# GNN kernel: per-step scale factors staged through fixed columns under a new semaphore, and several waits re-placed inside loop bodies

A Trainium2 kernel in raw Bass, reviewed for correctness before it was run.

## The reference

~~~python
import numpy as np
import jax
import jax.numpy as jnp
def _softmax(x, axis=-1):
    return jax.nn.softmax(x, axis=axis)
def _gelu(x):
    return jax.nn.gelu(x, approximate=True)
def _silu(x):
    return jax.nn.silu(x)
def _sigmoid(x):
    return jax.nn.sigmoid(x)
def _layernorm(x, axis=-1, eps=1e-05):
    m = jnp.mean(x, axis=axis, keepdims=True)
    v = jnp.var(x, axis=axis, keepdims=True)
    return (x - m) / jnp.sqrt(v + eps)
def _scatter_add(tgt, idx, src, axis=0):
    return tgt.at[idx].add(src)
def _segment_sum(src, seg, n):
    return jax.ops.segment_sum(src, seg, n)
kernel_name = 'mk_gnn_preln_d2_gnn_r32_714f70'
def setup_inputs(seed: int=0):
    np.random.seed(seed)
    _w = jnp.asarray
    def _rec_inputs():
        import jax
        import jax.numpy as jnp
        _gk = jax.random.key(seed)
        x = -0.000202 + 1 * jax.random.normal(jax.random.fold_in(_gk, 1), (3125, 128), jnp.float32)
        _s = jax.random.randint(jax.random.fold_in(_gk, 2), (25000,), 0, 3125, jnp.int32)
        _d = jax.random.randint(jax.random.fold_in(_gk, 3), (25000,), 0, 3125, jnp.int32)
        _loop = jnp.arange(3125, dtype=jnp.int32)
        src = jnp.concatenate([_s, _d, _loop])
        dst = jnp.concatenate([_d, _s, _loop])
        _o = jnp.argsort(dst, stable=True)
        src = src[_o]
        dst = dst[_o]
        return (x, src, dst)
    x, src, dst = _rec_inputs()
    def _L0_gnn_setup():
        import jax, jax.numpy as jnp
        import numpy as np
        N_NODES = 50000
        N_EDGES = 25000
        IN_DIM = 128
        HID = 128
        TIME = 6.0
        STEPS = 12
        key = jax.random.key(seed)
        ks = jax.random.split(key, 8)
        gat_out = jax.random.normal(ks[0], (N_NODES, IN_DIM), dtype=jnp.float32)
        edge_index = jax.random.randint(ks[1], (2, N_EDGES), 0, N_NODES, dtype=jnp.int64)
        W_in = jax.random.normal(ks[2], (IN_DIM, HID), dtype=jnp.float32) * (1.0 / np.sqrt(IN_DIM))
        b_in = jnp.zeros((HID,), dtype=jnp.float32)
        W1 = jax.random.normal(ks[3], (HID, 2 * HID), dtype=jnp.float32) * (1.0 / np.sqrt(HID))
        b1 = jnp.zeros((2 * HID,), dtype=jnp.float32)
        W2 = jax.random.normal(ks[4], (2 * HID, HID), dtype=jnp.float32) * (1.0 / np.sqrt(2 * HID))
        b2 = jnp.zeros((HID,), dtype=jnp.float32)
        clearance = jnp.full((1,), 0.1, dtype=jnp.float32)
        return {'gat_out': gat_out, 'edge_index': edge_index, 'W_in': W_in, 'b_in': b_in, 'W1': W1, 'b1': b1, 'W2': W2, 'b2': b2, 'clearance': clearance}
    _L0_gnn_all = _L0_gnn_setup()
    _L0_gnn_in = {k: v for k, v in _L0_gnn_all.items() if k in ('W_in', 'b_in', 'W1', 'b1', 'W2', 'b2', 'clearance')}
    del _L0_gnn_all
    def _L1_gnn_setup():
        import jax, jax.numpy as jnp
        import numpy as np
        N_NODES = 50000
        N_EDGES = 25000
        D_IN = 128
        D_HID = 128
        D_OUT = 128
        def gcn_conv(x, src, dst, W, b):
            N = x.shape[0]
            h = x @ W
            deg = jnp.zeros((N,), h.dtype).at[dst].add(jnp.ones((), h.dtype))
            dinv = jax.lax.rsqrt(deg)
            norm = dinv[src] * dinv[dst]
            msg = h[src] * norm[:, None]
            out = jax.ops.segment_sum(msg, dst, num_segments=N)
            return out + b
        key = jax.random.key(seed)
        ks = jax.random.split(key, 6)
        x = jax.random.normal(ks[0], (N_NODES, D_IN), dtype=jnp.float32)
        edge_index = jax.random.randint(ks[1], (2, N_EDGES), 0, N_NODES, dtype=jnp.int64)
        s_in = 1.0 / np.sqrt(D_IN)
        s_hid = 1.0 / np.sqrt(D_HID)
        W1 = jax.random.normal(ks[2], (D_IN, D_HID), dtype=jnp.float32) * s_in
        b1 = jnp.zeros((D_HID,), dtype=jnp.float32)
        W2 = jax.random.normal(ks[3], (D_HID, D_OUT), dtype=jnp.float32) * s_hid
        b2 = jnp.zeros((D_OUT,), dtype=jnp.float32)
        return {'x': x, 'edge_index': edge_index, 'W1': W1, 'b1': b1, 'W2': W2, 'b2': b2}
    _L1_gnn_all = _L1_gnn_setup()
    _L1_gnn_in = {k: v for k, v in _L1_gnn_all.items() if k in ('W1', 'b1', 'W2', 'b2')}
    del _L1_gnn_all
    return {'x': x, 'src': src, 'dst': dst, 'L0_gnn_W_in': _L0_gnn_in['W_in'], 'L0_gnn_b_in': _L0_gnn_in['b_in'], 'L0_gnn_W1': _L0_gnn_in['W1'], 'L0_gnn_b1': _L0_gnn_in['b1'], 'L0_gnn_W2': _L0_gnn_in['W2'], 'L0_gnn_b2': _L0_gnn_in['b2'], 'L0_gnn_clearance': _L0_gnn_in['clearance'], 'L1_gnn_W1': _L1_gnn_in['W1'], 'L1_gnn_b1': _L1_gnn_in['b1'], 'L1_gnn_W2': _L1_gnn_in['W2'], 'L1_gnn_b2': _L1_gnn_in['b2']}
def reference(x, src, dst, L0_gnn_W_in, L0_gnn_b_in, L0_gnn_W1, L0_gnn_b1, L0_gnn_W2, L0_gnn_b2, L0_gnn_clearance, L1_gnn_W1, L1_gnn_b1, L1_gnn_W2, L1_gnn_b2):
    import jax
    import jax.numpy as jnp
    def _L0_gnn_ref(gat_out, edge_index, W_in, b_in, W1, b1, W2, b2, clearance):
        import jax, jax.numpy as jnp
        import numpy as np
        N_NODES = 50000
        N_EDGES = 25000
        IN_DIM = 128
        HID = 128
        TIME = 6.0
        STEPS = 12
        N = gat_out.shape[0]
        dt = TIME / STEPS
        src, dst = (edge_index[0], edge_index[1])
        h = jnp.tanh(gat_out @ W_in + b_in)
        deg = jax.ops.segment_sum(jnp.ones((src.shape[0],), dtype=h.dtype), dst, num_segments=N)
        deg = jnp.clip(deg, 1.0, None)[:, None]
        decay = jax.nn.relu(clearance)
        def step(h, _):
            agg = jax.ops.segment_sum(h[src], dst, num_segments=N) / deg
            diff = jnp.tanh(jax.nn.gelu(agg @ W1 + b1, approximate=False) @ W2 + b2)
            h = h + (diff - decay * h) * dt
            return (h, None)
        h, _ = jax.lax.scan(step, h, None, length=STEPS)
        return h
    def _L1_gnn_ref(x, edge_index, W1, b1, W2, b2):
        import jax, jax.numpy as jnp
        import numpy as np
        N_NODES = 50000
        N_EDGES = 25000
        D_IN = 128
        D_HID = 128
        D_OUT = 128
        def gcn_conv(x, src, dst, W, b):
            N = x.shape[0]
            h = x @ W
            deg = jnp.zeros((N,), h.dtype).at[dst].add(jnp.ones((), h.dtype))
            dinv = jax.lax.rsqrt(deg)
            norm = dinv[src] * dinv[dst]
            msg = h[src] * norm[:, None]
            out = jax.ops.segment_sum(msg, dst, num_segments=N)
            return out + b
        N = x.shape[0]
        loop = jnp.arange(N, dtype=edge_index.dtype)
        src = jnp.concatenate([edge_index[0], loop])
        dst = jnp.concatenate([edge_index[1], loop])
        h = jax.nn.relu(gcn_conv(x, src, dst, W1, b1))
        out = gcn_conv(h, src, dst, W2, b2)
        return out
    edge_index = jnp.stack([src, dst])
    h = jnp.maximum(_layernorm(x, axis=-1), 0.0)
    x = x + _L0_gnn_ref(h, edge_index, L0_gnn_W_in, L0_gnn_b_in, L0_gnn_W1, L0_gnn_b1, L0_gnn_W2, L0_gnn_b2, L0_gnn_clearance)
    h = jnp.maximum(_layernorm(x, axis=-1), 0.0)
    x = x + _L1_gnn_ref(h, edge_index, L1_gnn_W1, L1_gnn_b1, L1_gnn_W2, L1_gnn_b2)
    return x
_drawn_inputs = setup_inputs
def setup_inputs(seed=0):
    import zlib
    import numpy as np
    out = dict(_drawn_inputs(seed))
    spreads = {'L0_gnn_b_in': (0.0, 0.1),
     'L0_gnn_b1': (0.0, 0.1),
     'L0_gnn_b2': (0.0, 0.1),
     'L1_gnn_b1': (0.0, 0.296),
     'L1_gnn_b2': (0.0, 0.1)}
    factors = {}
    for name, (base, spread) in spreads.items():
        noise = np.random.default_rng([zlib.crc32(name.encode()), seed]).standard_normal(out[name].shape)
        drawn = base * np.exp(spread * noise) if base else spread * noise
        out[name] = jnp.asarray(drawn.astype(out[name].dtype))
    for name, factor in factors.items():
        out[name] = (out[name] * factor).astype(out[name].dtype)
    return out
~~~

## The kernel before

This version passed the check below.

Parts that the change does not touch are left out, as marked.

~~~python
from contextlib import ExitStack
import concourse.bass as bass
from concourse import mybir
F32 = mybir.dt.float32
F16 = mybir.dt.float16
I32 = mybir.dt.int32
ALU = mybir.AluOpType
ACT = mybir.ActivationFunctionType
AX = mybir.AxisListType
NODES = 3125
P = 125
TILES = NODES // P
EDGES = 53125
FEAT = 128
HID = 256
STEPS = 12
DT = 0.5
EPS = 1e-5
GROUP_TILES = 4
GROUPS = [(g * GROUP_TILES, min(GROUP_TILES, TILES - g * GROUP_TILES)) for g in range(7)]
NG = len(GROUPS)
TAIL = NG - 1
WIN = 5
WINDOWS = NODES // WIN
WCOLS = WINDOWS // P
SLOTS = 128
CHUNK = EDGES // P
BANK_WIN = 4
BATCH = 3 * BANK_WIN
BATCHES = WINDOWS // BATCH
BLOCK = NODES // 5
HALVES = [(0, 313), (313, BLOCK - 313)]
SUB = 5
TURNS = CHUNK // SUB
SPLIT_TOP = 14
LN_SCALE = 2.0**11
def gnn_kernel(nc, x, src, dst, W_in, b_in, W1, b1, W2, b2, clearance, G1, gb1, G2, gb2, out):
    ctx = ExitStack()
    with ctx:
        def sb(name, shape, dt):
            return ctx.enter_context(nc.sbuf_tensor(name, shape, dt))
        def sem(name):
            return ctx.enter_context(nc.semaphore(name))
        rdeg_dram = nc.dram_tensor("rdeg_scratch", (NODES,), F32).ap()
        dinv_dram = nc.dram_tensor("dinv_scratch", (NODES,), F32).ap()
        deg_dram = nc.dram_tensor("deg_scratch", (NODES,), F32).ap()
        x2_dram = nc.dram_tensor("x2_scratch", (NODES, FEAT), F32).ap()
        rest_dram = nc.dram_tensor("rest_scratch", (TILES, P, NODES), F16).ap()
        adj_flat = sb("adj", [P, TILES * NODES + 1], F16)
        adj = adj_flat[:, 0:TILES * NODES].rearrange("p (k d) -> p k d", k=TILES)
        state = sb("state", [P, TILES, FEAT], F32)
        hi = sb("hi", [P, TILES, FEAT], F16)
        lo = sb("lo", [P, TILES, FEAT], F16)
        w_in = sb("w_in", [FEAT, FEAT], F32)
        w1 = sb("w1", [FEAT, HID], F32)
        w2 = sb("w2", [FEAT, 2, FEAT], F32)
        wg = sb("wg", [FEAT, 2, FEAT], F32)
        bias = sb("bias", [P, 4, FEAT], F32)
        b1c = sb("b1c", [FEAT, 2], F32)
        ident = sb("ident", [P, P], F32)
        rest_tile = sb("rest_tile", [P, GROUP_TILES * P], F16)
        cols = sb("cols", [128, 292], F32)
        flag = sb("flag", [1, 1], I32)
        scratch = sb("scratch", [128, 5587], F32)
        at = [0]
        def col(n):
            at[0] += n
            return cols[:, at[0] - n:at[0]]
        decay = col(1)
        keep = col(1)
        bound = col(STEPS + 1)
        pow2 = col(STEPS + 1)
        scale = col(STEPS + 1)
        unscale = col(STEPS + 1)
        top = col(4)
        mean_var = col(TILES * 2)
        ln_a = col(TILES)
        ln_b = col(TILES)
        dinv_col = col(TILES)
        part_max = col(8)
        deg = col(TILES)
        rdeg = col(TILES)
        root = col(TILES)
        dinv = col(TILES)
        assert at[0] <= 292
        row = scratch[:, 0:NODES]
        xload = scratch[0:P, 0:TILES * FEAT].rearrange("p (k f) -> p k f", f=FEAT)
        o = TILES * FEAT
        agg = [scratch[:, o:o + 500], scratch[:, o + 500:o + 625]]
        o += 625
        hid = [scratch[:, o:o + 1000].rearrange("p (h n) -> p h n", h=2),
               scratch[:, o + 1000:o + 1250].rearrange("p (h n) -> p h n", h=2)]
        lnt = [scratch[0:P, o:o + 512], scratch[0:P, o + 512:o + 1024]]
        o += 1250
        act_out = scratch[0:P, o:o + 512]
        stats = scratch[0:P, o:o + TILES * 6].rearrange("p (k s) -> p k s", s=6)
        ones_row = scratch[0:1, o - 225:o - 97]
        assert o + 512 == 5587
        half = scratch[:, :].bitcast(F16)
        nl, nr = 128 * BATCH, P * BATCH
        count12 = half[:, 0:nl].rearrange("p (i w) -> p i w", w=BATCH)
        o = nl
        Lb, Rb = [], []
        for _ in range(2):
            Lb.append(half[:, o:o + nl].rearrange("p (i w) -> p i w", w=BATCH))
            Rb.append(half[:, o + nl:o + nl + nr].rearrange("p (i w) -> p i w", w=BATCH))
# ... lines 107 to 109 left out
        o += 1252
        assert o <= 5587 * 2
        yT = [scratch[:, 768 + 500 * i:1268 + 500 * i] for i in range(2)]
        etanh = [scratch[0:P, 1768 + 512 * i:2280 + 512 * i] for i in range(2)]
# ... lines 114 to 132 left out
        g_deg = scratch[0:1, h // 2:h // 2 + BLOCK]
        assert h // 2 + BLOCK <= 5587
        room = adj_flat[:, :].bitcast(F32)
        roomi = adj_flat[:, :].bitcast(I32)
# ... lines 137 to 167 left out
        total = place(1)
        assert o[0] <= TILES * NODES // 2
        ps = ctx.enter_context(nc.psum_tensor("ps", [128, 8, 512], F32))
        ps_agg = [ps[:, 0, :], ps[:, 1, :], ps[:, 2, :]]
# ... lines 172 to 187 left out
        s_flag = sem("flag_ready")
        s_deg1 = sem("degrees_with_loops")
        s_sqrt = sem("degree_roots_ready")
        s_norms = sem("degree_norms_ready")
        s_norms_out = sem("degree_norms_stored")
        s_norms_in = sem("inverse_degrees_loaded")
        s_var = sem("variances_ready")
        s_std = sem("deviations_ready")
        s_y = sem("entry_rows_ready")
        s_yT = sem("entry_rows_transposed")
        s_yTc = sem("entry_columns_copied")
        s_e = sem("entry_products_ready")
        s_eb = sem("entry_biased")
        s_et = sem("entry_tanh_ready")
        s_v = sem("vector_chain")
        s_kc = sem("window_keys_copied")
        s_tab = sem("scale_tables_ready")
        s_lr = [sem(f"one_hots_ready{u}") for u in range(2)]
        s_mm = [sem(f"windows_multiplied{u}") for u in range(2)]
        s_ev = [sem(f"windows_stored{u}") for u in range(2)]
        s_last = [sem(f"last_window_{n}") for n in ("one_hots", "multiplied", "stored")]
        s_hi = sem("hi_ready")
        s_lo = sem("lo_ready")
        s_agg = sem("sums_over_edges_ready")
        s_aggT = sem("means_ready")
        s_hid = sem("hidden_products_ready")
        s_gelu = sem("gelu_ready")
        s_out = sem("step_products_ready")
        s_bias = sem("step_biased")
        s_tanh = sem("step_tanh_ready")
        s_upd = sem("state_updated")
        s_rest = [sem(f"rest_loaded{g}") for g in range(NG)]
        s_restu = sem("rest_used")
        g_in = sem("general_edges_loaded")
        g_count = sem("general_count_made")
        g_conv = sem("general_chain")
        g_ready = sem("general_one_hots_ready")
        g_done = sem("general_turn_multiplied")
        g_tile = sem("general_tile_summed")
        g_restk = sem("general_rest_kept")
        g_kept = sem("general_tile_kept")
        g_store = sem("general_rest_stored")
        g_degk = sem("general_degrees_kept")
# ... lines 231 to 260 left out
        def _(sp):
# ... lines 262 to 271 left out
            for i, b in enumerate((b_in, b2, gb1, gb2)):
                sp.dma_start(bias[:, i, :], b.rearrange("(a f) -> a f", a=1).broadcast_to((P, FEAT))
                             ).then_inc(s_w, 16)
            with nc.allow_non_contiguous_dma("a bias of 256 as two columns"):
                sp.dma_start(b1c[:, :], b1.rearrange("(h p) -> p h", p=FEAT)).then_inc(s_w, 16)
            with nc.allow_non_contiguous_dma("one float on every partition"):
                sp.dma_start(decay, clearance.rearrange("(a f) -> a f", a=1).broadcast_to((128, 1))
# ... lines 279 to 281 left out
            with sp.If(missed != 0):
# ... lines 283 to 285 left out
                with sp.Fori(0, 5) as j:
                    with sp.Fori(0, TILES) as k:
                        sp.wait_ge(g_kept, j * TILES + k + 1)
                        sp.dma_start(rest_dram[bass.ds(k, 1), :, bass.ds(j * BLOCK, BLOCK)].rearrange("k p d -> p (k d)"),
                                     g_rest).then_inc(g_store, 16)
                    sp.wait_ge(g_degk, j + 1)
                    sp.dma_start(deg_dram[bass.ds(j * BLOCK, BLOCK)].rearrange("(a n) -> a n", a=1),
                                 g_deg).then_inc(g_degs, 16)
                sp.wait_ge(g_store, 16 * 5 * TILES)
# ... lines 295 to 342 left out
        def _(pool):
# ... lines 344 to 355 left out
            for g in range(WCOLS):
                nc.gpsimd.indirect_dma_start(
                    rows_i[:, g, :], None, dst.rearrange("(n o) -> n o", o=1),
                    bass.IndirectOffsetOnAxis(ap=chunk_i[:, g:g + 1], axis=0)).then_inc(s_rows[g], 16)
            pool.wait_ge(s_start, 1)
            for g in range(WCOLS):
                for rows, edges in ((wdst_i, dst), (wsrc_i, src)):
                    nc.gpsimd.indirect_dma_start(
                        rows[:, g, :], None, edges.rearrange("(n o) -> n o", o=1),
                        bass.IndirectOffsetOnAxis(ap=start_i[:, g:g + 1], axis=0)).then_inc(s_wedges, 16)
            pool.wait_ge(s_flag, 1)
            missed = pool.value_load(flag[0:1, 0:1], min_val=0, max_val=1)
# ... lines 368 to 371 left out
        def _(pe):
# ... lines 373 to 409 left out
            mm.then_inc(s_keysT, 1)
            pe.wait_ge(s_kc, 1)
            def window(buf, w, bank, place):
                target = bank[:, 0:TILES * BANK_WIN * WIN].rearrange("p (k c) -> p k c", k=TILES)
# ... lines 414 to 426 left out
            with pe.If(missed != 0):
                pe.wait_ge(s_last[2], 1)
                pe.wait_ge(g_conv, 1)
                def tile_sum(j, number, left):
                    first = (j * (TILES + 1) + number) * TURNS
                    pe.wait_ge(g_ready, first + 1)
# ... lines 433 to 452 left out
            def edge_sums(turn, g, split, first):
# ... lines 454 to 456 left out
                for k in range(TILES):
                    if g == 0 and k % GROUP_TILES == 0:
                        pe.wait_ge(split, first + k // GROUP_TILES + 1)
                    if k == TILES - 1:
                        with pe.If(missed != 0):
                            with pe.Fori(0, TILES) as r:
                                pe.wait_ge(s_rest[g], (turn * TILES + r + 1) * 16)
                                nc.tensor.matmul(bank, hi[:, bass.ds(r, 1), :].rearrange("p k f -> p (k f)"),
                                                 rest_tile[:, 0:n], start=False, stop=False)
                                nc.tensor.matmul(bank, lo[:, bass.ds(r, 1), :].rearrange("p k f -> p (k f)"),
                                                 rest_tile[:, 0:n], start=False, stop=False).then_inc(s_restu, 1)
                    nc.tensor.matmul(bank, hi[:, k, :], adj[:, k, c0:c0 + n], start=(k == 0), stop=False)
# ... lines 469 to 525 left out
        @block.scalar
        def _(act):
            def split_hi(group, state_count, factor):
                act.wait_ge(s_upd, state_count)
                nc.scalar.activation(tiles_of(hi, group), tiles_of(state, group), ACT.Copy, scale=factor
                                     ).then_inc(s_hi, 1)
            act.wait_ge(s_var, 1)
            nc.scalar.activation(ln_a[0:P, :], ln_b[0:P, :], ACT.Sqrt).then_inc(s_std, 1)
            act.wait_ge(s_tab, 1)
            for g in range(NG):
                n = GROUPS[g][1] * FEAT
                act.wait_ge(s_eb, g + 1)
                if g >= 2:
                    act.wait_ge(s_upd, g - 1)
                nc.scalar.activation(etanh[g % 2][:, 0:n], ps[0:P, 2 + g % 2, 0:n], ACT.Tanh).then_inc(s_et, 1)
                if g >= 1:
                    split_hi(g - 1, g, scale[0:P, 0:1])
            split_hi(TAIL, NG, scale[0:P, 0:1])
            with act.Fori(0, BATCHES // 2) as i:
                for u in range(2):
                    act.wait_ge(s_mm[u], i + 1)
                    nc.scalar.activation(
                        adj[:, :, bass.ds((i * 2 + u) * BATCH * WIN, BATCH * WIN)].rearrange(
                            "p k (b c) -> p b k c", b=3),
                        ps[0:P, 3 * u:3 * u + 3, 0:TILES * BANK_WIN * WIN].rearrange(
                            "p b (k c) -> p b k c", k=TILES), ACT.Copy).then_inc(s_ev[u], 1)
            act.wait_ge(s_last[1], 1)
            nc.scalar.activation(
                adj[:, :, NODES - WIN:NODES],
                ps[0:P, 6, 0:TILES * BANK_WIN * WIN].rearrange("p (k c) -> p k c", k=TILES)[:, :, 0:WIN],
                ACT.Copy).then_inc(s_last[2], 1)
            act.wait_ge(s_deg1, 1)
            nc.scalar.activation(root[0:P, :], root[0:P, :], ACT.Sqrt).then_inc(s_sqrt, 1)
            with act.Fori(0, STEPS) as t:
                def gelu(g):
                    n = GROUPS[g][1] * P
                    act.wait_ge(s_out, t * NG + (g if g < TAIL else 0))
                    for h in range(2):
                        act.wait_ge(s_hid, t * 2 * NG + 2 * g + h + 1)
                        nc.scalar.activation(hid[g == TAIL][:, h, 0:n], ps_hid[h][:, 0:n], ACT.Gelu,
                                             bias=b1c[:, h:h + 1], scale=unscale[:, bass.ds(t, 1)]
                                             ).then_inc(s_gelu, 1)
                def tanh(g):
                    n = GROUPS[g][1] * FEAT
                    act.wait_ge(s_bias, t * NG + g + 1)
                    act.wait_ge(s_upd, (t + 1) * NG + g)
                    nc.scalar.activation(act_out[:, 0:n], ps_out[g == TAIL][0:P, 0:n], ACT.Tanh
                                         ).then_inc(s_tanh, 1)
                def next_hi(g):
                    split_hi(g, (t + 1) * NG + g + 1, scale[0:P, bass.ds(t + 1, 1)])
                for g in range(1, NG):
                    if g >= 2:
                        tanh(g - 2)
                    gelu(g - 1)
                gelu(TAIL)
                act.wait_ge(s_agg, (t + 1) * NG)
                for g in range(3):
                    next_hi(g)
                tanh(TAIL - 1)
                for g in range(3, TAIL - 1):
                    next_hi(g)
                tanh(TAIL)
                for g in range(TAIL - 1, NG):
                    next_hi(g)
            act.wait_ge(s_x2v, 1)
            nc.scalar.activation(ln_a[0:P, :], ln_b[0:P, :], ACT.Sqrt).then_inc(s_x2s, 1)
            act.wait_ge(s_top, 1)
            act.wait_ge(c_agg[0], NG)
            for g in range(NG):
                nc.scalar.activation(tiles_of(hi, g), tiles_of(state, g), ACT.Copy, scale=top[0:P, 2:3]
                                     ).then_inc(c_hi, 1)
        @block.vector
        def _(dve):
# ... lines 599 to 603 left out
            V = nc.vector
            dve.wait_ge(s_first, 16)
            dve.wait_ge(s_const, 3)
            link(V.tensor_copy(first, first_i))
            V.tensor_scalar(below, thresholds, first, None, ALU.is_gt).then_inc(s_below, 1)
            dve.wait_ge(s_chunk, 1)
            link(V.tensor_scalar(chunk_f, ps[0:P, 7, 0:WCOLS], -1.0, 0.0, ALU.add, ALU.max))
            link(V.tensor_scalar(chunk_f, chunk_f, float(CHUNK), None, ALU.mult))
            V.tensor_copy(chunk_i, chunk_f).then_inc(s_chunk_i, 1)
            dve.wait_ge(s_w, 16 * 11)
            link(V.tensor_scalar(keep, decay, 0.0, -DT, ALU.max, ALU.mult))
            link(V.tensor_scalar(keep, keep, 1.0, None, ALU.add))
            link(V.scalar_tensor_tensor(out=decay, in0=keep, scalar=-1.0, in1=keep, op0=ALU.mult, op1=ALU.max))
            link(V.memset(bound[:, 0:1], 2.0))
            for t in range(STEPS):
                link(V.tensor_scalar(bound[:, t + 1:t + 2], bound[:, t:t + 1], decay, 1.0 / (2 * DT),
                                     ALU.mult, ALU.add))
            def power_of_two(dst_, inverse, src_):
                link(V.tensor_scalar(dst_.bitcast(I32), src_.bitcast(I32), 0x7F800000, None, ALU.bitwise_and))
                link(V.tensor_scalar(inverse.bitcast(I32), dst_.bitcast(I32), -1.0, float(254 << 23),
                                     ALU.mult, ALU.add))
            power_of_two(pow2, scale, bound)
            link(V.tensor_scalar(scale, scale, 2.0**SPLIT_TOP, None, ALU.mult))
            V.tensor_scalar(unscale, pow2, 2.0**-SPLIT_TOP * DT, None, ALU.mult).then_inc(s_tab, 1)
            mv = mean_var[0:P, :].rearrange("p (k s) -> p k s", s=2)
            def statistics(rows):
# ... lines 630 to 636 left out
                link(last)
                return V.tensor_scalar(ln_b[0:P, :], mv[:, :, 1], EPS, None, ALU.add)
            statistics(lambda g: dve.wait_ge(s_x[g], 16)).then_inc(s_var, 1)
            dve.wait_ge(s_std, 1)
            link(V.reciprocal(ln_a[0:P, :], ln_a[0:P, :]))
            link(V.scalar_tensor_tensor(out=ln_b[0:P, :], in0=mv[:, :, 0], scalar=-1.0, in1=ln_a[0:P, :],
                                        op0=ALU.mult, op1=ALU.mult))
            for g, (k0, nt) in enumerate(GROUPS):
                for k in range(k0, k0 + nt):
                    last = V.tensor_scalar(state[:, k, :], state[:, k, :], ln_a[0:P, k:k + 1], ln_b[0:P, k:k + 1],
                                           ALU.mult, ALU.add)
                last.then_inc(s_y, 1)
            for g in range(WCOLS):
# ... lines 650 to 653 left out
            link(V.tensor_tensor(start_f, found, chunk_f, ALU.add))
            link(V.tensor_scalar(start_f, start_f, float(EDGES - SLOTS), None, ALU.min))
            V.tensor_copy(start_i, start_f).then_inc(s_start, 1)
            def split_lo(group, hi_count, factor):
                dve.wait_ge(s_hi, hi_count)
                V.scalar_tensor_tensor(out=tiles_of(lo, group), in0=tiles_of(state, group), scalar=factor,
                                       in1=tiles_of(hi, group), op0=ALU.mult, op1=ALU.subtract).then_inc(s_lo, 1)
            def bias_of(row_, nt):
                return bias[:, row_:row_ + 1, :].broadcast_to((P, nt, FEAT))
            def entry_copy(g):
                n = GROUPS[g][1] * P
                dve.wait_ge(s_yT, g + 1)
                if g >= 2:
                    dve.wait_ge(s_e, g - 1)
                V.tensor_scalar(yT[g % 2][:, 0:n], ps[:, g % 2, 0:n], 0.0, None, ALU.max).then_inc(s_yTc, 1)
            def entry_bias(g):
                nt = GROUPS[g][1]
# ... lines 671 to 673 left out
            def entry_state(g):
                n = GROUPS[g][1] * FEAT
                dve.wait_ge(s_et, g + 1)
                V.tensor_scalar(tiles_of(state, g), etanh[g % 2][:, 0:n], 1 / DT, None, ALU.mult).then_inc(s_upd, 1)
            entry_copy(0)
            for g in range(NG):
# ... lines 680 to 684 left out
                if g >= 2:
                    split_lo(g - 2, g - 1, scale[0:P, 0:1])
            entry_state(TAIL)
            split_lo(TAIL - 1, TAIL, scale[0:P, 0:1])
            split_lo(TAIL, NG, scale[0:P, 0:1])
            n = WCOLS * SLOTS
            dve.wait_ge(s_wedges, 16 * 2 * WCOLS)
# ... lines 692 to 695 left out
            for d in range(WIN):
                last = V.tensor_scalar(hits[:, :, d, :], wdst, float(d), None, ALU.is_equal)
            link(last)
            link(V.tensor_reduce(deg[0:P, :].rearrange("p (g d) -> p g d", g=WCOLS), hits, AX.X, ALU.add))
            V.tensor_reduce(deg_sum, deg[0:P, :], AX.X, ALU.add).then_inc(s_deg, 1)
            w_ = wdst.rearrange(flat)
            link(V.tensor_scalar(over, wsrc, 0.5 - P / 2, 1.0 / P, ALU.add, ALU.mult))
            link(V.tensor_copy(quot_i, over))
            link(V.tensor_copy(quot, quot_i))
            link(V.scalar_tensor_tensor(out=rem, in0=quot, scalar=-float(P), in1=wsrc, op0=ALU.mult, op1=ALU.add))
            link(V.tensor_scalar(over, rem, float(P), None, ALU.is_ge))
            link(V.tensor_tensor(quot, quot, over, ALU.add))
            link(V.scalar_tensor_tensor(out=rem, in0=over, scalar=-float(P), in1=rem, op0=ALU.mult, op1=ALU.add))
            V.tensor_scalar(over, w_, 0.0, None, ALU.is_ge)
            link(V.scalar_tensor_tensor(out=keyf, in0=quot, scalar=float(WIN), in1=w_, op0=ALU.mult, op1=ALU.add))
            link(V.scalar_tensor_tensor(out=inside, in0=w_, scalar=float(WIN), in1=over, op0=ALU.is_lt, op1=ALU.mult))
            link(V.scalar_tensor_tensor(out=keyf, in0=keyf, scalar=1.0, in1=inside, op0=ALU.add, op1=ALU.mult))
            V.tensor_scalar(keyf, keyf, -1.0, None, ALU.add).then_inc(s_keys, 1)
            dve.wait_ge(s_degsum, 1)
            link(V.tensor_copy(total, ps[0:P, 7, 8:9]))
            V.tensor_scalar(flag[0:1, 0:1], total[0:1, :], float(EDGES), None, ALU.not_equal).then_inc(s_flag, 1)
            dve.wait_ge(s_keysT, 1)
            for n_, t_ in enumerate((src_lo, key)):
                V.tensor_copy(t_[:, 0:4 * P], ps[:, 2 * n_, 0:4 * P])
                last = V.tensor_copy(t_[:, 4 * P:5 * P], ps[:, 2 * n_ + 1, 0:P])
            last.then_inc(s_kc, 1)
            dve.wait_ge(s_kc, 1)
            def one_hots(u, first_window, nw):
                for buf, keys in ((Lb[u], src_lo), (Rb[u], key)):
                    m = buf.shape[1]
                    k_ = keys[:, bass.ds(first_window, nw)].rearrange("p (o w) -> p o w", o=1).broadcast_to((128, m, nw))
                    last_ = V.tensor_tensor(buf[:, :, 0:nw], count12[:, 0:m, 0:nw], k_, ALU.is_equal)
                return last_
            with dve.Fori(0, BATCHES // 2) as i:
                for u in range(2):
                    dve.wait_ge(s_mm[u], i)
                    one_hots(u, (i * 2 + u) * BATCH, BATCH).then_inc(s_lr[u], 1)
            dve.wait_ge(s_mm[0], BATCHES // 2)
            one_hots(0, WINDOWS - 1, 1).then_inc(s_last[0], 1)
            missed = dve.value_load(flag[0:1, 0:1], min_val=0, max_val=1)
            with dve.If(missed != 0):
                dve.wait_ge(s_last[2], 1)
                dve.wait_ge(g_in, 32)
                dve.wait_ge(g_count, 1)
                V.tensor_copy(e_dst, e_raw.bitcast(I32))
                V.tensor_copy(e_src, e_sk.bitcast(I32))
                V.memset(g_one, 1.0)
                V.memset(g_zero, 0.0).then_inc(g_conv, 1)
                dve.wait_ge(g_conv, 1)
                def turns(j, number, with_left):
                    first_turn = (j * (TILES + 1) + number) * TURNS
                    with dve.Fori(0, TURNS) as c:
                        dve.wait_ge(g_done, first_turn + c)
                        for s in range(SUB):
                            at_ = bass.ds(c * SUB + s, 1)
                            if with_left:
                                V.tensor_scalar(gL[:, s, :], c625[:, 0:128], e_sk[:, at_], None, ALU.is_equal)
                            last_ = V.tensor_scalar(gR[:, s, :], c625, e_dst[:, at_], None, ALU.is_equal)
                        last_.then_inc(g_ready, 1)
                    dve.wait_ge(g_tile, j * (TILES + 1) + number + 1)
                per_block = TILES + 2
                with dve.Fori(0, 5) as j:
                    V.tensor_copy(e_sk, e_src).then_inc(g_conv, 1)
                    dve.wait_ge(g_conv, j * per_block + 2)
                    with dve.Fori(0, TILES) as k:
                        turns(j, k, True)
                        dve.wait_ge(g_store, (j * TILES + k) * 16)
                        for b, (c0, n_) in enumerate(HALVES):
                            last = V.tensor_copy(g_rest[:, c0:c0 + n_], ps[0:P, b, 0:n_])
                        last.then_inc(g_restk, 1)
                        dve.wait_ge(g_restk, j * TILES + k + 1)
                        for b, (c0, n_) in enumerate(HALVES):
                            last = V.tensor_tensor(
                                adj[:, bass.ds(k, 1), bass.ds(j * BLOCK + c0, n_)].rearrange("p k d -> p (k d)"),
                                ps[0:P, b, 0:n_], g_rest[:, c0:c0 + n_], ALU.subtract)
                        last.then_inc(g_kept, 1)
                        V.tensor_scalar(e_sk, e_sk, -float(P), None, ALU.add).then_inc(g_conv, 1)
                        dve.wait_ge(g_conv, j * per_block + k + 3)
                    turns(j, TILES, False)
                    dve.wait_ge(g_degs, j * 16)
                    for b, (c0, n_) in enumerate(HALVES):
                        last = V.tensor_copy(g_deg[:, c0:c0 + n_], ps[0:1, b, 0:n_])
                    last.then_inc(g_degk, 1)
                    V.tensor_scalar(e_dst, e_dst, -float(BLOCK), None, ALU.add).then_inc(g_conv, 1)
                    dve.wait_ge(g_conv, j * per_block + TILES + 3)
                dve.wait_ge(g_degl, 16)
            V.tensor_scalar(root[0:P, :], deg[0:P, :], 1.0, None, ALU.add).then_inc(s_deg1, 1)
            link(V.tensor_scalar(rdeg[0:P, :], deg[0:P, :], 1.0, None, ALU.max))
            link(V.reciprocal(rdeg[0:P, :], rdeg[0:P, :]))
            dve.wait_ge(s_sqrt, 1)
            V.reciprocal(dinv[0:P, :], root[0:P, :]).then_inc(s_norms, 1)
            dve.wait_ge(s_norms_in, 32)
            with dve.Fori(0, STEPS) as t:
                def means(g):
                    k0, nt = GROUPS[g]
                    n_ = nt * P
                    dve.wait_ge(s_agg, t * NG + g + 1)
                    dve.wait_ge(s_hid, t * 2 * NG + (2 * g if g < TAIL else 0))
                    V.tensor_tensor(agg[g == TAIL][:, 0:n_], ps_agg[2 if g == TAIL else g % 2][:, 0:n_],
                                    row[:, k0 * P:k0 * P + n_], ALU.mult).then_inc(s_aggT, 1)
                def add_bias(g):
                    nt = GROUPS[g][1]
                    dve.wait_ge(s_out, t * NG + g + 1)
                    p_ = ps_out[g == TAIL][0:P, 0:nt * FEAT].rearrange("p (k f) -> p k f", f=FEAT)
                    V.tensor_tensor(p_, p_, bias_of(1, nt), ALU.add).then_inc(s_bias, 1)
                def update(g):
                    n_ = GROUPS[g][1] * FEAT
                    dve.wait_ge(s_tanh, t * NG + g + 1)
                    V.scalar_tensor_tensor(out=tiles_of(state, g), in0=tiles_of(state, g), scalar=keep[0:P, :],
                                           in1=act_out[:, 0:n_], op0=ALU.mult, op1=ALU.add).then_inc(s_upd, 1)
                def next_lo(g):
                    split_lo(g, (t + 1) * NG + g + 1, scale[0:P, bass.ds(t + 1, 1)])
                for g in range(TAIL):
                    if g >= 2:
                        add_bias(g - 2)
                        update(g - 2)
                    means(g)
                means(TAIL)
                add_bias(TAIL - 2)
                update(TAIL - 2)
                for g in range(3):
                    next_lo(g)
                add_bias(TAIL - 1)
                update(TAIL - 1)
                for g in range(3, TAIL - 1):
                    next_lo(g)
                add_bias(TAIL)
                update(TAIL)
                for g in range(TAIL - 1, NG):
                    next_lo(g)
            aflat = adj_flat
            step = NODES + P
            diag = aflat[:, 0:(TILES - 1) * step].rearrange("p (k r) -> p k r", r=step)[:, :, 0:P]
            V.tensor_tensor(diag, diag, ident[:, :].rearrange("p (o d) -> p o d", o=1).broadcast_to((P, TILES - 1, P)),
                            ALU.add)
            corner = aflat[:, (TILES - 1) * step:(TILES - 1) * step + P]
            V.tensor_tensor(corner, corner, ident[:, :], ALU.add).then_inc(s_diag, 1)
            dve.wait_ge(s_upd, (STEPS + 1) * NG)
            for g in range(NG):
                dve.wait_ge(s_xr[g], 16)
                V.scalar_tensor_tensor(out=tiles_of(state, g), in0=tiles_of(state, g), scalar=DT,
                                       in1=tiles_of(xload, g), op0=ALU.mult, op1=ALU.add).then_inc(s_x2, 1)
            dve.wait_ge(s_x2, NG)
            statistics(lambda g: None).then_inc(s_x2v, 1)
            dve.wait_ge(s_x2s, 1)
            link(V.reciprocal(ln_a[0:P, :], ln_a[0:P, :]))
            link(V.scalar_tensor_tensor(out=ln_a[0:P, :], in0=ln_a[0:P, :], scalar=LN_SCALE, in1=dinv_col[0:P, :],
                                        op0=ALU.mult, op1=ALU.mult))
            link(V.scalar_tensor_tensor(out=ln_b[0:P, :], in0=mv[:, :, 0], scalar=-1.0, in1=ln_a[0:P, :],
                                        op0=ALU.mult, op1=ALU.mult))
            for g, (k0, nt) in enumerate(GROUPS):
                t_ = lnt[g % 2]
                n_ = nt * FEAT
                for i in range(nt):
                    k = k0 + i
                    last = V.tensor_scalar(t_[:, i * FEAT:(i + 1) * FEAT], state[:, k, :], ln_a[0:P, k:k + 1],
                                           ln_b[0:P, k:k + 1], ALU.mult, ALU.add)
                link(last)
                link(V.tensor_scalar(tiles_of(hi, g), t_[:, 0:n_], 0.0, None, ALU.max))
                V.scalar_tensor_tensor(out=tiles_of(lo, g), in0=t_[:, 0:n_], scalar=0.0, in1=tiles_of(hi, g),
                                       op0=ALU.max, op1=ALU.subtract).then_inc(c_lo[0], 1)
            for layer in range(2):
                def scaled(g):
# ... lines 859 to 863 left out
                    V.tensor_tensor(agg[g == TAIL][:, 0:n_], ps_agg[2 if g == TAIL else g % 2][:, 0:n_],
                                    row[:, k0 * P:k0 * P + n_], ALU.mult).then_inc(c_aggT[layer], 1)
                def rows_out(g):
                    k0, nt = GROUPS[g]
# ... lines 868 to 872 left out
                    ins = V.scalar_tensor_tensor(out=a_, in0=p_, scalar=back, in1=bias_of(2 + layer, nt),
                                                 op0=ALU.mult, op1=ALU.add)
                    if layer == 0:
                        ins.then_inc(c_use[0], 1)
                        dve.wait_ge(c_use[0], g + 1)
                        d_ = dinv_col[0:P, k0:k0 + nt].rearrange("p (k o) -> p k o", o=1).broadcast_to((P, nt, FEAT))
                        link(V.scalar_tensor_tensor(out=state[:, k0:k0 + nt, :], in0=a_, scalar=0.0, in1=d_,
                                                    op0=ALU.max, op1=ALU.mult))
                        V.tensor_reduce(part_max[0:P, g:g + 1], tiles_of(state, g), AX.X, ALU.max)
                    else:
# ... lines 883 to 896 left out
                if layer == 0:
# ... lines 898 to 901 left out
                    dve.wait_ge(s_mxT, 2)
                    link(V.tensor_scalar(top[:, 0:1], ps[:, 7, 128:129], 2.0**-100, None, ALU.max))
                    power_of_two(top[:, 1:2], top[:, 2:3], top[:, 0:1])
                    link(V.tensor_scalar(top[:, 3:4], top[:, 1:2], 2.0**-SPLIT_TOP, None, ALU.mult))
                    V.tensor_scalar(top[:, 2:3], top[:, 2:3], 2.0**SPLIT_TOP, None, ALU.mult).then_inc(s_top, 1)
                    dve.wait_ge(s_top, 1)
                    for g in range(NG):
                        dve.wait_ge(c_hi, g + 1)
                        V.scalar_tensor_tensor(out=tiles_of(lo, g), in0=tiles_of(state, g), scalar=top[0:P, 2:3],
                                               in1=tiles_of(hi, g), op0=ALU.mult, op1=ALU.subtract
                                               ).then_inc(c_lo[1], 1)
_INS = ["x", "src", "dst", "L0_gnn_W_in", "L0_gnn_b_in", "L0_gnn_W1", "L0_gnn_b1", "L0_gnn_W2", "L0_gnn_b2",
        "L0_gnn_clearance", "L1_gnn_W1", "L1_gnn_b1", "L1_gnn_W2", "L1_gnn_b2"]
_OUTS = [((NODES, FEAT), "float32")]
def kernel(**inputs):
# ... lines 917 to 922 left out
    for name in _INS:
        a = _np.ascontiguousarray(inputs[name])
        arrays[f"in_{name}_dram"] = a
        args.append(nc.dram_tensor(f"in_{name}_dram", a.shape, _mybir.dt.from_np(a.dtype), kind="ExternalInput").ap())
    for i, (shape, dtype) in enumerate(_OUTS):
        dt = _mybir.dt.from_np(_np.dtype(dtype))
        args.append(nc.dram_tensor(f"out_{i}_dram", shape, dt, kind="ExternalOutput").ap())
# ... lines 930 to 934 left out
~~~

## The change

The twelve-step loop used to read its power-of-two factors from tables at a register-held column, on both ScalarE and VectorE. VectorE now copies the current step's factors into two fixed columns, `now_unscale` and `next_scale`, and announces them on `s_now`, so every consumer reads a fixed address. In the fallback path for missed edges, the waits on `g_conv` move from after each update into `turns`, just before the updated keys are read. The loop that stores the adjacency windows also waits for the key copies in its own body.

~~~diff
--- before.py
+++ after.py
@@ -58,9 +58,9 @@
         bias = sb("bias", [P, 4, FEAT], F32)
         b1c = sb("b1c", [FEAT, 2], F32)
         ident = sb("ident", [P, P], F32)
         rest_tile = sb("rest_tile", [P, GROUP_TILES * P], F16)
-        cols = sb("cols", [128, 292], F32)
+        cols = sb("cols", [128, 296], F32)
         flag = sb("flag", [1, 1], I32)
         scratch = sb("scratch", [128, 5587], F32)
         at = [0]
         def col(n):
@@ -71,8 +71,10 @@
         bound = col(STEPS + 1)
         pow2 = col(STEPS + 1)
         scale = col(STEPS + 1)
         unscale = col(STEPS + 1)
+        now_unscale = col(1)
+        next_scale = col(1)
         top = col(4)
         mean_var = col(TILES * 2)
         ln_a = col(TILES)
         ln_b = col(TILES)
@@ -81,9 +83,9 @@
         deg = col(TILES)
         rdeg = col(TILES)
         root = col(TILES)
         dinv = col(TILES)
-        assert at[0] <= 292
+        assert at[0] <= 296
         row = scratch[:, 0:NODES]
         xload = scratch[0:P, 0:TILES * FEAT].rearrange("p (k f) -> p k f", f=FEAT)
         o = TILES * FEAT
         agg = [scratch[:, o:o + 500], scratch[:, o + 500:o + 625]]
@@ -205,8 +207,9 @@
         s_lr = [sem(f"one_hots_ready{u}") for u in range(2)]
         s_mm = [sem(f"windows_multiplied{u}") for u in range(2)]
         s_ev = [sem(f"windows_stored{u}") for u in range(2)]
         s_last = [sem(f"last_window_{n}") for n in ("one_hots", "multiplied", "stored")]
+        s_now = sem("step_scales_ready")
         s_hi = sem("hi_ready")
         s_lo = sem("lo_ready")
         s_agg = sem("sums_over_edges_ready")
         s_aggT = sem("means_ready")
@@ -543,8 +546,9 @@
             split_hi(TAIL, NG, scale[0:P, 0:1])
             with act.Fori(0, BATCHES // 2) as i:
                 for u in range(2):
                     act.wait_ge(s_mm[u], i + 1)
+                    act.wait_ge(s_kc, 1)
                     nc.scalar.activation(
                         adj[:, :, bass.ds((i * 2 + u) * BATCH * WIN, BATCH * WIN)].rearrange(
                             "p k (b c) -> p b k c", b=3),
                         ps[0:P, 3 * u:3 * u + 3, 0:TILES * BANK_WIN * WIN].rearrange(
@@ -562,18 +566,19 @@
                     act.wait_ge(s_out, t * NG + (g if g < TAIL else 0))
                     for h in range(2):
                         act.wait_ge(s_hid, t * 2 * NG + 2 * g + h + 1)
                         nc.scalar.activation(hid[g == TAIL][:, h, 0:n], ps_hid[h][:, 0:n], ACT.Gelu,
-                                             bias=b1c[:, h:h + 1], scale=unscale[:, bass.ds(t, 1)]
+                                             bias=b1c[:, h:h + 1], scale=now_unscale
                                              ).then_inc(s_gelu, 1)
                 def tanh(g):
                     n = GROUPS[g][1] * FEAT
                     act.wait_ge(s_bias, t * NG + g + 1)
                     act.wait_ge(s_upd, (t + 1) * NG + g)
                     nc.scalar.activation(act_out[:, 0:n], ps_out[g == TAIL][0:P, 0:n], ACT.Tanh
                                          ).then_inc(s_tanh, 1)
                 def next_hi(g):
-                    split_hi(g, (t + 1) * NG + g + 1, scale[0:P, bass.ds(t + 1, 1)])
+                    split_hi(g, (t + 1) * NG + g + 1, next_scale[0:P, :])
+                act.wait_ge(s_now, t + 1)
                 for g in range(1, NG):
                     if g >= 2:
                         tanh(g - 2)
                     gelu(g - 1)
@@ -744,8 +749,9 @@
                 dve.wait_ge(g_conv, 1)
                 def turns(j, number, with_left):
                     first_turn = (j * (TILES + 1) + number) * TURNS
                     with dve.Fori(0, TURNS) as c:
+                        dve.wait_ge(g_conv, j * per_block + number + 2)
                         dve.wait_ge(g_done, first_turn + c)
                         for s in range(SUB):
                             at_ = bass.ds(c * SUB + s, 1)
                             if with_left:
@@ -755,9 +761,8 @@
                     dve.wait_ge(g_tile, j * (TILES + 1) + number + 1)
                 per_block = TILES + 2
                 with dve.Fori(0, 5) as j:
                     V.tensor_copy(e_sk, e_src).then_inc(g_conv, 1)
-                    dve.wait_ge(g_conv, j * per_block + 2)
                     with dve.Fori(0, TILES) as k:
                         turns(j, k, True)
                         dve.wait_ge(g_store, (j * TILES + k) * 16)
                         for b, (c0, n_) in enumerate(HALVES):
@@ -769,16 +774,14 @@
                                 adj[:, bass.ds(k, 1), bass.ds(j * BLOCK + c0, n_)].rearrange("p k d -> p (k d)"),
                                 ps[0:P, b, 0:n_], g_rest[:, c0:c0 + n_], ALU.subtract)
                         last.then_inc(g_kept, 1)
                         V.tensor_scalar(e_sk, e_sk, -float(P), None, ALU.add).then_inc(g_conv, 1)
-                        dve.wait_ge(g_conv, j * per_block + k + 3)
                     turns(j, TILES, False)
                     dve.wait_ge(g_degs, j * 16)
                     for b, (c0, n_) in enumerate(HALVES):
                         last = V.tensor_copy(g_deg[:, c0:c0 + n_], ps[0:1, b, 0:n_])
                     last.then_inc(g_degk, 1)
                     V.tensor_scalar(e_dst, e_dst, -float(BLOCK), None, ALU.add).then_inc(g_conv, 1)
-                    dve.wait_ge(g_conv, j * per_block + TILES + 3)
                 dve.wait_ge(g_degl, 16)
             V.tensor_scalar(root[0:P, :], deg[0:P, :], 1.0, None, ALU.add).then_inc(s_deg1, 1)
             link(V.tensor_scalar(rdeg[0:P, :], deg[0:P, :], 1.0, None, ALU.max))
             link(V.reciprocal(rdeg[0:P, :], rdeg[0:P, :]))
@@ -803,17 +806,21 @@
                     dve.wait_ge(s_tanh, t * NG + g + 1)
                     V.scalar_tensor_tensor(out=tiles_of(state, g), in0=tiles_of(state, g), scalar=keep[0:P, :],
                                            in1=act_out[:, 0:n_], op0=ALU.mult, op1=ALU.add).then_inc(s_upd, 1)
                 def next_lo(g):
-                    split_lo(g, (t + 1) * NG + g + 1, scale[0:P, bass.ds(t + 1, 1)])
+                    split_lo(g, (t + 1) * NG + g + 1, next_scale[0:P, :])
+                dve.wait_ge(s_hi, (t + 1) * NG)
+                V.tensor_scalar(now_unscale, unscale[:, bass.ds(t, 1)], 1.0, None, ALU.mult)
+                V.tensor_scalar(next_scale, scale[:, bass.ds(t + 1, 1)], 1.0, None, ALU.mult).then_inc(s_now, 1)
                 for g in range(TAIL):
                     if g >= 2:
                         add_bias(g - 2)
                         update(g - 2)
                     means(g)
                 means(TAIL)
                 add_bias(TAIL - 2)
                 update(TAIL - 2)
+                dve.wait_ge(s_now, t + 1)
                 for g in range(3):
                     next_lo(g)
                 add_bias(TAIL - 1)
                 update(TAIL - 1)
~~~

## The check

The check is the build for the chip, then a run in the instruction-level simulator with its race detector on. The run must end, and the outputs must be finite and agree with the reference within bounds. The ways it can end:

A. it passes
B. a data race: two accesses to the same memory (SBUF, PSUM or DRAM) that nothing orders, a PSUM bank conflict among them
C. a semaphore race: a wait that different increments can meet, or an increment or clear that is not ordered with a wait and can change what the wait sees
D. deadlock or hang: instructions wait on each other for ever, whether the build finds the cycle, the simulator stops, or the run times out
E. NaN or inf turns up in an output or on the way
F. wrong values: finite, but they differ from the reference by more than the check allows
G. a read of memory that was never written or still holds another tile's data, or an access out of bounds
H. the build refuses the kernel: no space, an operand or instruction that the hardware rules do not allow, or a check of the builder such as low-precision accumulation
I. the chip stops the program with an error

## The review, before the run

**Reuse of `next_scale` and `now_unscale` (least trusted).** VectorE rewrites both columns on every trip, while ScalarE reads them in `gelu` and `next_hi`.
- The guard is `dve.wait_ge(s_hi, (t + 1) * NG)`.
- Entry makes `s_hi` 7: six calls `split_hi(g - 1, g, ...)` plus the tail. Each step adds 3 + 2 + 2 = 7 through `next_hi`.
- At t=0 the wait is for 7. At t=1 it is for 14, which is every `next_hi` of step 0.
- All `gelu` calls of a step precede its `next_hi` calls on ScalarE's in-order stream. The same wait therefore releases `now_unscale`.

**VectorE against itself.**
- `next_lo(6)` reads `next_scale` as a pointer scalar. The next trip overwrites it with no completion wait on `next_lo(6)` itself.
- This is a write after an earlier read on one strict FIFO engine. The later write cannot overtake the earlier read.
- The passing version appears to contain the same shape. After the last step, `next_lo(5)` and `next_lo(6)` read `state`. The x2 update then writes those tiles behind a wait on `s_upd` that predates them; part of the `s_xr` ordering is not shown.
- The dangerous direction, read after write, is covered by `dve.wait_ge(s_now, t + 1)` before the first `next_lo`.

**Publishing.** The two copies issue in order and the second carries `.then_inc(s_now, 1)`. Its completion also covers `now_unscale`. ScalarE takes `act.wait_ge(s_now, t + 1)` before its first `gelu`, so both columns are valid for the whole step.

**Deadlock.**
- VectorE at step t needs only the `s_hi` count from step t-1.
- ScalarE at step t needs `s_now` = t+1, which VectorE gives before `means(0)`.
- VectorE's last `next_lo` of a step already waits for the same `s_hi` count, so no new cycle appears.
- `s_now` cannot run ahead, because t+2 needs (t+2)*7 on `s_hi`.

**Indices and numerics.**
- `scale` has 13 columns and `t + 1` reaches 12. `unscale` is read at 0..11.
- Hi and lo of step t+1 both use `scale[t+1]`, and step t's `gelu` uses `unscale[t]`, as before.
- Multiplying fp32 by 1.0 is exact.
- VectorE now reads `unscale`, which it wrote at `s_tab`. Many later `link` waits stand between.
- Shapes agree: [128,1] against 128 hidden partitions, and `next_scale[0:P, :]` against 125.

**Space.**
- Columns used go from 291 to 293, within 296.
- The visible SBUF tensors total about 212,500 bytes per partition. The Trainium skill's SBUF page gives about 208 KiB usable, which is 212,992.
- The growth is 16 bytes. At 32-byte padding, 1168 and 1184 both occupy 1184.
- One semaphore is added, and the visible list is below the 256 on the core, of which some are reserved.

**Fallback path, `g_conv`.** One increment comes before the loops, then 27 per block: one copy, 25 subtractions and one `e_dst` update.
- `turns` waits for `j*27 + number + 2`.
- At number=0 this is j*27+2, the `e_sk` copy, which also follows the previous block's `e_dst` update.
- At number=k it is the subtraction of tile k-1. At number=25 it is j*27+27, the last subtraction.
- Every compare that reads `e_sk` or `e_dst` sits after that wait, inside the `c` loop.
- Writes to them follow `dve.wait_ge(g_tile, ...)`, so all earlier reads have finished.
- The `e_sk` copy of the next block follows `turns(j, TILES, False)`, which waited for the last `e_sk` write.
- `per_block` is assigned before `turns` is called, so the closure resolves.
- The final `e_dst` write is followed in order by the instruction that signals `s_deg1`, before the scratch is reused.
- Five nodes gather about 85 edges against 128 slots, so these inputs should not enter the path.

**`act.wait_ge(s_kc, 1)`.** VectorE makes that increment before any one-hot. The PE already waits for it before the windows, so this wait adds no cycle and costs only an instruction.

PSUM banks and their ordering are unchanged.

Chances: A 88%, B 5%, C 2%, D 2%, E 0.5%, F 1%, G 0.5%, H 0.5%, I 0.5%.

Forecast: A

## The result

The version failed with a data race.

~~~text
RaceCondition: Single-core race (core 0)
WRITE(cols) without proper synchronization with prior op READ(cols) which is DVE instruction #306, but this WRITE is only synchronized with DVE instructions through #304.
Prior Instruction I-3693 : DVE TensorScalarPtr wait:S[hi_ready]>=R[DVE_tmp_3690] out=[dt.float16@lo_set+3072:[[3200, 125], [1, 128]]] in=[dt.float32@state_set+3072:[[3200, 125], [1, 128]], dt.float32@cols_set+55:[[296, 125], [1, 1]], dt.float16@hi_set+3072:[[3200, 125], [1, 128]]] op0=AluOpType.mult reverse0=False op1=AluOpType.subtract reverse1=False apply_transpose=False is_tensor_scalar_addr=False is_scalar_tensor_tensor=True is_tensor_tensor_scan=False negate_second_output=False  update:S[lo_ready]++1
Current Instruction I-3579 : DVE TensorScalarPtr out=[dt.float32@cols_set+55:[[296, 128], [1, 1]]] in=[dt.float32@cols_set:R[DVE_tmp_3584][[296, 128], [1, 1]], 1] op0=AluOpType.mult reverse0=False op1=AluOpType.bypass reverse1=False apply_transpose=False is_tensor_scalar_addr=False is_scalar_tensor_tensor=False is_tensor_tensor_scan=False negate_second_output=False  update:S[step_scales_ready]++1
~~~

## The repair

A later version passed the same check. Against the failing version:

~~~diff
--- before.py
+++ after.py
@@ -803,18 +803,19 @@
                     V.tensor_tensor(p_, p_, bias_of(1, nt), ALU.add).then_inc(s_bias, 1)
                 def update(g):
                     n_ = GROUPS[g][1] * FEAT
                     dve.wait_ge(s_tanh, t * NG + g + 1)
                     V.scalar_tensor_tensor(out=tiles_of(state, g), in0=tiles_of(state, g), scalar=keep[0:P, :],
                                            in1=act_out[:, 0:n_], op0=ALU.mult, op1=ALU.add).then_inc(s_upd, 1)
                 def next_lo(g):
                     split_lo(g, (t + 1) * NG + g + 1, next_scale[0:P, :])
                 dve.wait_ge(s_hi, (t + 1) * NG)
+                dve.wait_ge(s_lo, (t + 1) * NG)
                 V.tensor_scalar(now_unscale, unscale[:, bass.ds(t, 1)], 1.0, None, ALU.mult)
                 V.tensor_scalar(next_scale, scale[:, bass.ds(t + 1, 1)], 1.0, None, ALU.mult).then_inc(s_now, 1)
                 for g in range(TAIL):
                     if g >= 2:
                         add_bias(g - 2)
                         update(g - 2)
                     means(g)
                 means(TAIL)
                 add_bias(TAIL - 2)
~~~

## Why

**The two accesses.** Counting columns in `cols` gives `decay` 0, `keep` 1, `bound` 2–14, `pow2` 15–27, `scale` 28–40, `unscale` 41–53, `now_unscale` 54 and `next_scale` 55. The message's `cols_set+55` is therefore `next_scale`.

The prior read has `state_set+3072`. Since 3072 / 128 = 24, that is tile 24, the single tile of group 6, so the instruction is `next_lo(TAIL)`. The current write updates `step_scales_ready`, so it is the `next_scale` copy at the top of a following trip. The printout does not name the trip.

**Why nothing orders them.** `next_lo(TAIL)` ends the trip's VectorE work. The next trip begins with `dve.wait_ge(s_hi, (t + 1) * NG)` and the two copies.

In trip t-1, `next_lo(6)` itself waited on `s_hi` for ((t-1)+1)*7 + 6 + 1 = (t+1)*7. The top of trip t waits for the same number. For t = 1 both are 14. The guard is already met before the last reader starts, so it says nothing about that reader's completion.

What the guard does prove is older. The last `s_hi` increment of a step is ScalarE's `next_hi(6)`, which first waited in `split_hi` on `s_upd` for `update(TAIL)`. On VectorE the order is `update(TAIL)`, `next_lo(5)`, `next_lo(6)`. If the tool numbers these consecutively, they are #304, #305 and #306, which fits "only synchronized with DVE instructions through #304". By that reading `next_lo(5)`, which also reads column 55, is equally uncovered.

The earlier version could not meet this race. It read `scale[0:P, bass.ds(t + 1, 1)]`, a table that the loop never rewrites. Staging the factor in one reused column created the write after read.

**The repair.** It adds one line, `dve.wait_ge(s_lo, (t + 1) * NG)`, before the copies. In the code shown, only `split_lo` increments `s_lo`.
- Entry adds 5 + 1 + 1 = 7.
- Each step adds 3 + 2 + 2 = 7.

Before trip t's own `next_lo` calls, the total can reach at most (t+1)*7. The wait is therefore met only when every earlier `split_lo` has completed, `next_lo(5)` and `next_lo(6)` of the previous trip included. At t = 0 it waits for entry work that does not read `next_scale`, which is harmless.

No cycle arises. The awaited instructions stand earlier on the same engine and depend on `next_hi` calls of the previous step, or at t = 0 on the entry's `split_hi` calls. The wait supplies the missing completion order, so it is a cure and does not merely quiet the check.

The repair touches nothing else. The new `s_kc` wait, the moved `g_conv` waits and the wider `cols` tensor have no part in the reported conflict, and the later version keeps them and passes.

**Not settled.** The failing run stopped at this report, so its output values are unknown.

## On a chip

Nothing shown demonstrates harm on a chip. The PSUM page of the Trainium skill calls VectorE's queue strict FIFO, and the VectorE page measures stale data between two instructions only for a read after a write with no semaphore; neither gives a measurement of a later instruction's write overtaking an earlier read, and here the `now_unscale` copy also stands between the reader and the writer. If the write did land first, the low half of group 5 or 6 would be split with the next step's factor. The factors are powers of two that consecutive steps may share; where they differ, the sums would be wrong.

## The review in hindsight

The review named the right place as least trusted, and then closed it with this step: "This is a write after an earlier read on one strict FIFO engine. The later write cannot overtake the earlier read." Issue order was taken as proof of completion order without a line of code that waits on the reader.

The support offered was a supposed same shape in the passing version, whose ordering the review itself called partly not shown. That cannot close a suspicion.

The arithmetic was at hand. The review noted that "VectorE's last `next_lo` of a step already waits for the same `s_hi` count" and used it only to rule out a deadlock. The same fact shows that the guard at the trip's top is met before that reader runs. The reader's completion is announced on `s_lo`, and no VectorE line between that reader and the copies waited on it. Race was given 5%.

The conclusions on the ScalarE readers, the counts on `s_hi` and `s_now`, and the column indices are contradicted by neither run, though for `gelu` the review again argued from in-order issue.

## What to carry to other kernels

When a value read from a never-rewritten table is staged in one reused buffer, every reader of that buffer gains a write after read at the next trip, including readers on the engine that does the writing. For each reader, find the semaphore that its own completion, or that of a later compute instruction on its engine, raises, and check that the rewriting instruction waits for it, directly or through a chain of waits, or that an explicit drain covers the reader; in this run the race detector did not accept VectorE's program order in its place. A guard whose count the last reader also waited for before starting cannot cover that reader.
